# A change to a kernel

A Trainium2 kernel in Tile for eight cores. Each change is traced through the code before it is run; then its result is given, and at the end why.

## The inputs

From the reference program:

~~~python
kernel_name = 'mk_adj_resnorm_d1_adj_r2_a086b0'
_drawn_inputs = setup_float32
def setup_float32(seed: int=0):
    np.random.seed(seed)
    _w = jnp.asarray
    def _rec_inputs():
        import jax
        import jax.numpy as jnp
        _gk = jax.random.key(0)
        x = -0.0005963 + 1.001 * jax.random.normal(jax.random.fold_in(_gk, 1), (2048, 256), jnp.float32)
        _a = jax.random.bernoulli(jax.random.fold_in(_gk, 2), 0.00195312, (2048, 2048))
        _a = jnp.logical_or(_a, jnp.swapaxes(_a, -1, -2))
        _a = jnp.logical_or(_a, jnp.eye(2048, dtype=bool))
        _af = _a.astype(jnp.float32)
        adj = _af
        return (x, adj)
    x, adj = _rec_inputs()
    def _L0_gnn_setup():
        import jax, jax.numpy as jnp
        import numpy as np
        N = 3072
        D_IN = 256
        D_OUT = 256
        DENSITY = 0.005
        key = jax.random.key(0)
        ks = jax.random.split(key, 12)
        x = jax.random.normal(ks[0], (N, D_IN), dtype=jnp.float32)
        adj_a = (jax.random.uniform(ks[1], (N, N)) < DENSITY).astype(jnp.float32)
        adj_b = (jax.random.uniform(ks[2], (N, N)) < DENSITY).astype(jnp.float32)
        W_sa = jax.random.normal(ks[3], (D_IN, D_OUT), dtype=jnp.float32) * (1.414 / np.sqrt(D_IN + D_OUT))
        a_sa = jax.random.normal(ks[4], (1, 2 * D_OUT), dtype=jnp.float32) * (1.414 / np.sqrt(1 + 2 * D_OUT))
        stdv = 1.0 / np.sqrt(D_OUT)
        W_gcnb = jax.random.uniform(ks[5], (D_IN, D_OUT), minval=-stdv, maxval=stdv, dtype=jnp.float32)
        b_gcnb = jax.random.uniform(ks[6], (D_OUT,), minval=-stdv, maxval=stdv, dtype=jnp.float32)
        s = 1.0 / np.sqrt(2 * D_IN)
        Wa = jax.random.uniform(ks[7], (1, 2 * D_IN), minval=-s, maxval=s, dtype=jnp.float32)
        ba = jax.random.uniform(ks[8], (1,), minval=-s, maxval=s, dtype=jnp.float32)
        Wb = jax.random.uniform(ks[9], (1, 2 * D_IN), minval=-s, maxval=s, dtype=jnp.float32)
        bb = jax.random.uniform(ks[10], (1,), minval=-s, maxval=s, dtype=jnp.float32)
        return {'x': x, 'adj_a': adj_a, 'adj_b': adj_b, 'W_sa': W_sa, 'a_sa': a_sa, 'W_gcnb': W_gcnb, 'b_gcnb': b_gcnb, 'Wa': Wa, 'ba': ba, 'Wb': Wb, 'bb': bb}
    _L0_gnn_all = _L0_gnn_setup()
    _L0_gnn_in = {k: v for k, v in _L0_gnn_all.items() if k in ('W_sa', 'a_sa', 'W_gcnb', 'b_gcnb', 'Wa', 'ba', 'Wb', 'bb')}
    del _L0_gnn_all
    return {'x': x, 'adj': adj, 'L0_gnn_W_sa': _L0_gnn_in['W_sa'], 'L0_gnn_a_sa': _L0_gnn_in['a_sa'], 'L0_gnn_W_gcnb': _L0_gnn_in['W_gcnb'], 'L0_gnn_b_gcnb': _L0_gnn_in['b_gcnb'], 'L0_gnn_Wa': _L0_gnn_in['Wa'], 'L0_gnn_ba': _L0_gnn_in['ba'], 'L0_gnn_Wb': _L0_gnn_in['Wb'], 'L0_gnn_bb': _L0_gnn_in['bb']}
def setup_float32(seed=0):
    import zlib
    import numpy as np
    out = dict(_drawn_inputs(seed))
    spreads = {}
    factors = {'L0_gnn_a_sa': 2.97, 'L0_gnn_b_gcnb': 8.0, 'L0_gnn_Wa': 2.918}
    for name, (base, spread) in spreads.items():
        noise = np.random.default_rng([zlib.crc32(name.encode()), seed]).standard_normal(out[name].shape)
        drawn = base * np.exp(spread * noise) if base else spread * noise
        out[name] = jnp.asarray(drawn.astype(out[name].dtype))
    for name, factor in factors.items():
        out[name] = (out[name] * factor).astype(out[name].dtype)
    return out
def setup_inputs():
    return {k: jnp.asarray(v).astype(jnp.bfloat16) for k, v in setup_float32(0).items()}
~~~

## The kernel

This version passes the check below.

~~~python
from concourse import mybir, bass
from concourse.libnrt import (
    PhysicalAddress,
    get_dma_mask_from_physical,
    logical_to_physical_core_id,
)
BF = mybir.dt.bfloat16
F32 = mybir.dt.float32
ALU = mybir.AluOpType
AF = mybir.ActivationFunctionType
ET = mybir.EngineType
G = 4
def input_shard_spec():
    return {"adj": (("core_a", "core_b", "hbm"), None)}
def kernel(tc, ins, outs):
    nc = tc.nc
    x, adj = ins["x"], ins["adj"]
    W_sa, a_sa = ins["L0_gnn_W_sa"], ins["L0_gnn_a_sa"]
    W_g, b_g = ins["L0_gnn_W_gcnb"], ins["L0_gnn_b_gcnb"]
    Wa, ba, Wb, bb = (ins["L0_gnn_" + k] for k in ("Wa", "ba", "Wb", "bb"))
    out = outs[0]
    ov = out.rearrange("(r h p) d -> h p r d", r=8, h=2)
    with (
        tc.sbuf_pool(name="sb", bufs=1) as sb,
        tc.psum_pool(name="ps", bufs=1) as ps,
    ):
        def S(shape, dt, name):
            return sb.tile(shape, dt, name=name)
        def P(shape, dt, name, tag):
            return ps.tile(shape, dt, name=name, tag=tag)
        arow = S([128, 512], BF, "arow")
        wsa = S([128, 2, 256], BF, "wsa")
        xi = S([128, 2, 256], BF, "xi")
        wg = S([128, 2, 256], BF, "wg")
        vrow = S([128, 128], BF, "vrow")
        brow = S([128, 256], BF, "brow")
        bab = S([128, 2], BF, "bab")
        xn = [S([128, G, 256], BF, f"xn{g}") for g in range(4)]
        at = [[S([128, 8, 128], BF, f"at{ic}{h}") for h in range(2)] for ic in range(2)]
        ident = S([128, 128], BF, "ident")
        ones = S([128, 512], BF, "ones")
        dummy = S([128, 1], F32, "dummy")
        mhalf = S([128, 1], F32, "mhalf")
        ev = [S([128, 8, 256], BF, f"ev{h}") for h in range(2)]
        zb = [P([128, 512], F32, f"zb{ic}", f"zb{ic}") for ic in range(2)]
        def x_in(q, g):
            q.dma_start(out=xn[g][:], in_=x[512 * g : 512 * g + 512, :].rearrange("(c p) d -> p c d", p=128))
        with tc.manual_schedule(engines={ET.PE, ET.Activation, ET.DVE, ET.SP, ET.Pool}):
            nc.vector.memset(dummy[:], 0.0)
            pid = nc.scalar.partition_id()
            nc.vector.memset(ones[:], 1.0)
            nc.vector.memset(mhalf[:], -0.5)
            nc.vector.memset(bab[:], 0.0)
            nc.gpsimd.memset(arow[:].bitcast(F32), 0.0)
            nc.gpsimd.memset(vrow[:], 0.0)
            nc.gpsimd.memset(brow[:], 0.0)
            st = [S([128, 9], F32, f"st{ic}") for ic in range(2)]
            for ic in range(2):
                nc.vector.memset(st[ic][:, 6:9], 0.0)
                nc.vector.memset(st[ic][:, 8:9], 256 * 4e-5)
            x_in(nc.sync, 0)
            nc.sync.dma_start(out=arow[0:1, :], in_=a_sa[:, :])
            nc.sync.dma_start(out=wsa[:], in_=W_sa.rearrange("(k p) d -> p k d", p=128))
            nc.scalar.dma_start(out=xi[:], in_=x[bass.ds(pid * 256, 256), :].rearrange("(c p) d -> p c d", p=128))
            nc.scalar.activation(out=dummy[:], in_=dummy[:], func=AF.Exp)
            x_in(nc.scalar, 1)
            for h in range(2):
                for ic in range(2):
                    if ic == 1 and h == 1:
                        x_in(nc.sync, 3)
                    nc.sync.dma_start_transpose(out=at[ic][h][:], in_=adj[128 * ic : 128 * ic + 128, 1024 * h : 1024 * h + 1024])
                if h == 0:
                    x_in(nc.sync, 2)
            nc.sync.dma_start(out=wg[:], in_=W_g.rearrange("(k p) d -> p k d", p=128))
            nc.sync.dma_start(out=bab[0:1, 0:1], in_=ba.rearrange("(o d) -> o d", o=1))
            nc.sync.dma_start(out=bab[0:1, 1:2], in_=bb.rearrange("(o d) -> o d", o=1))
            nc.gpsimd.affine_select(out=ident[:], in_=ones[:, 0:128], pattern=[[1, 128]], base=0,
                                    channel_multiplier=-1, compare_op=ALU.is_equal, fill=0.0)
            for h in range(2):
                nc.vector.memset(ev[h][:].bitcast(F32), 0.0)
            nc.gpsimd.dma_start(out=vrow[0:4, :], in_=Wa.rearrange("o (k p) -> (o k) p", p=128))
            nc.gpsimd.dma_start(out=vrow[4:8, :], in_=Wb.rearrange("o (k p) -> (o k) p", p=128))
            nc.gpsimd.dma_start(out=brow[0:1, :], in_=b_g.rearrange("(o d) -> o d", o=1))
            def warm(n):
                for k in range(n):
                    nc.tensor.matmul(zb[1][:], lhsT=ones[:, 0:128], rhs=ones[:], start=True, stop=True)
            warm(4)
            nc.tensor.matmul(zb[1][:, 0:256], lhsT=ones[:, 0:128], rhs=ones[:, 0:256], start=True, stop=True)
            abc = [P([128, 512], F32, f"abc{v}", t) for v, t in enumerate(("b1", "m"))]
            def abcmm(v):
                nc.tensor.matmul(abc[v][:, 0:256], lhsT=ones[:, 0:128], rhs=arow[:, 256 * v : 256 * v + 256], start=True, stop=True)
            abcmm(1)
            wf = S([128, 4], F32, "wf")
            wc = S([128, 4], BF, "wc")
            def dot(name, a, b, acc):
                junk = S([128, 256], BF, name)
                nc.vector.scalar_tensor_tensor(out=junk[:], in0=a, scalar=1.0, in1=b, op0=ALU.mult, op1=ALU.mult, accum_out=acc)
            def jw(v):
                for k in range(2):
                    dot(f"jw{v}{k}", wsa[:, k, :], abc[v][:, 0:256], wf[:, 2 * v + k : 2 * v + k + 1])
            def wcv(v):
                nc.vector.tensor_scalar(out=wc[:, 2 * v : 2 * v + 2], in0=wf[:, 2 * v : 2 * v + 2], scalar1=[1.0, -0.99][v],
                                        scalar2=None, op0=ALU.mult)
            vc = S([128, 12], BF, "vc")
            vv = vc[:].rearrange("p (g s k) -> p s k g", g=3, s=2)
            x2 = S([128, 2, 256], BF, "x2")
            xT = S([128, 2, 512], BF, "xT")
            nb = [None] * 4
            srv = {g: S([128, G], F32, f"srv{g}") for g in (1, 2, 3)}
            pj = [S([128, G], BF, f"pj{g}") for g in range(4)]
            pf = [S([128, G], F32, f"pf{g}") for g in range(4)]
            xs = [S([128, G, 256], BF, f"xs{g}") for g in range(4)]
            E = [S([128, G, 256], BF, f"E{g}") for g in range(4)]
            mk = [[S([128, 8, 128], BF, f"mk{ic}{h}") for h in range(2)] for ic in range(2)]
            em = [[S([128, G, 128], BF, f"em{ic}{g}") for g in range(4)] for ic in range(2)]
            def srdve(g, lo=0, hi=G):
                s = srv[g]
                for q in range(lo, hi):
                    dot(f"jx{g}{q}", xn[g][:, q, :], wrb[:], s[:, q : q + 1])
                nb[g] = s[:]
            def pexp(g):
                nc.scalar.activation(out=pf[g][:], in_=nb[g], func=AF.Exp, scale=1.0 / 99.0)
            def xscale(g, n=G):
                for q in range(n):
                    nc.gpsimd.tensor_scalar(out=xs[g][:, q, :], in0=xn[g][:, q, :], scalar1=pf[g][:, q : q + 1], scalar2=1.0,
                                            op0=ALU.mult, op1=ALU.mult)
                nc.gpsimd.tensor_copy(out=pj[g][:], in_=pf[g][:])
            def exps(g, lo=0, hi=G):
                for q in range(lo, hi):
                    nc.scalar.activation(out=E[g][:, q, :], in_=sl[:, 0:256], func=AF.Exp, scale=-0.99, bias=nb[g][:, q : q + 1])
            def mask(ic, h):
                nc.vector.tensor_scalar(out=mk[ic][h][:], in0=at[ic][h][:], scalar1=0.0, scalar2=None, op0=ALU.not_equal)
            def emin(ic, g, a=0, b=G):
                lo = 4 * (g % 2)
                nc.vector.tensor_tensor(out=em[ic][g][:, a:b, :], in0=E[g][:, a:b, 128 * ic : 128 * ic + 128],
                                        in1=mk[ic][g // 2][:, lo + a : lo + b, :], op=ALU.min)
            def mzb(ic, g, lo=0, hi=G):
                for q in range(lo, hi):
                    for d in range(2):
                        nc.tensor.matmul(zb[ic][:, 128 * d : 128 * d + 128], lhsT=xn[g][:, q, 128 * d : 128 * d + 128],
                                         rhs=at[ic][g // 2][:, 4 * (g % 2) + q, :],
                                         start=(g == 0 and q == 0 and d == 0), stop=(g == 3 and q == G - 1 and d == 1))
            def mden(ic, g):
                for q in range(G):
                    nc.tensor.matmul(den[ic], lhsT=em[ic][g][:, q, :], rhs=pj[g][:, q : q + 1],
                                     start=(g == 0 and q == 0), stop=(g == 3 and q == G - 1))
            def mza(ic, g, *ds, lo=0, hi=G):
                for q in range(lo, hi):
                    for d in ds:
                        nc.tensor.matmul(za[ic][d], lhsT=xs[g][:, q, 128 * d : 128 * d + 128], rhs=em[ic][g][:, q, :],
                                         start=(g == 0 and q == 0 and (ic == 1 or d == 0)),
                                         stop=(g == 3 and q == G - 1 and (ic == 1 or d == 1)))
            t0 = [P([128, 2, 256], BF, f"xT0p{h}", f"za{h}") for h in range(2)]
            wrb = S([128, 256], BF, "wrb")
            for h in range(2):
                for q in range(2):
                    for d in range(2):
                        nc.tensor.transpose(t0[h][:, d, 128 * q : 128 * q + 128], xn[0][:, 2 * h + q, 128 * d : 128 * d + 128], ident[:])
                nc.scalar.copy(out=xT[:, :, 256 * h : 256 * h + 256], in_=t0[h][:])
                if h == 0:
                    jw(1)
                    abcmm(0)
                    wcv(1)
                    jw(0)
            xtp = P([128, 2, 256], BF, "xtp", "sl")
            for ic in range(2):
                for d in range(2):
                    nc.tensor.transpose(xtp[:, d, 128 * ic : 128 * ic + 128], xi[:, ic, 128 * d : 128 * d + 128], ident[:])
            xiT = S([128, 2, 256], BF, "xiT")
            nc.scalar.copy(out=xiT[:], in_=xtp[:])
            wcv(0)
            nc.gpsimd.tensor_scalar(out=x2[:], in0=xi[:], scalar1=2.0, scalar2=1.0, op0=ALU.mult, op1=ALU.mult)
            nc.gpsimd.tensor_copy(out=vc[:, 10:12], in_=wc[:, 0:2])
            wrp = P([128, 512], F32, "wrp", "b2")
            for k in range(2):
                nc.tensor.matmul(wrp[:, 128 * k : 128 * k + 128], lhsT=wc[:, 2 + k : 3 + k].to_broadcast([128, 128]),
                                 rhs=ident[:], start=(k == 0), stop=(k == 1))
            nc.vector.tensor_copy(out=wrb[:], in_=wrp[:, 0:256])
            mzb(0, 0, 0, 1)
            def zbevac(ic):
                zbT[ic] = S([128, 256], BF, f"zbT{ic}")
                (nc.vector.tensor_copy, nc.scalar.copy)[ic](out=zbT[ic][:], in_=zb[ic][:, 0:256])
            def ownmm():
                for ic in range(2):
                    for d in range(2):
                        nc.tensor.matmul(gpt[:, 3 * ic : 3 * ic + 3], lhsT=xiT[:, d, 128 * ic : 128 * ic + 128],
                                         rhs=vv[:, 1, d, :], start=(ic == 0 and d == 0), stop=False)
            def gatemm():
                for ic in range(2):
                    o = gpt[:, 3 * ic : 3 * ic + 2]
                    nc.tensor.matmul(o, lhsT=ones[:, 0:128], rhs=bab[:], start=False, stop=False)
                    for k in range(2):
                        nc.tensor.matmul(o, lhsT=zbT[ic][:, 128 * k : 128 * k + 128], rhs=vv[:, 0, k, 0:2],
                                         start=False, stop=(ic == 1 and k == 1))
            def gatesc():
                gt = S([128, 4], F32, "gt")
                gv = gpt[:, 0:6].rearrange("p (i c) -> p i c", c=3)
                nc.scalar.activation(out=gt[:].rearrange("p (i c) -> p i c", c=2), in_=gv[:, :, 0:2], func=AF.Tanh, scale=0.5)
                nc.scalar.activation(out=epsc[:], in_=gv[:, :, 2], func=AF.Exp, scale=0.01)
                g = S([128, 4], F32, "gate")
                nc.scalar.activation(out=g[:], in_=gt[:], func=AF.Copy, scale=0.5, bias=0.5)
                for ic in range(2):
                    gate[ic] = g[:, 2 * ic : 2 * ic + 2]
            def obmm(ic):
                for d in range(2):
                    nc.tensor.matmul(ob[ic][:, 0:256], lhsT=zbT[ic][:, 128 * d : 128 * d + 128], rhs=wg[:, d, :],
                                     start=False, stop=(d == 1))
            def srmm(g, t):
                p = P([128, 512], F32, f"sr{g}p", ["m", "za0"][g])
                for q in range(G):
                    for d in range(2):
                        nc.tensor.matmul(p[:, q : q + 1], lhsT=t[:, d, 128 * q : 128 * q + 128], rhs=wc[:, 2 + d : 3 + d],
                                         start=(q == 0 and d == 0), stop=(q == G - 1 and d == 1))
                o = S([128, G], F32, f"nb{g}")
                nb[g] = o[:]
                def fin():
                    nc.scalar.activation(out=pf[g][:], in_=p[:, 0:G], func=AF.Exp, scale=1.0 / 99.0)
                    nc.scalar.copy(out=o[:], in_=p[:, 0:G])
                return fin
            nb0 = srmm(0, xT)
            nb0()
            vps = P([128, 512], F32, "vps", "b1")
            nc.tensor.matmul(vps[:, 0:8], lhsT=vrow[:], rhs=ident[:, 0:8], start=True, stop=True)
            xscale(0)
            nc.vector.tensor_copy(out=vc[:, 0:8], in_=vps[:, 0:8])
            sl = P([128, 512], F32, "sl", "sl")
            mzb(0, 0, 1, 3)
            for d in range(2):
                nc.tensor.matmul(sl[:, 0:256], lhsT=wc[:, d : d + 1].to_broadcast([128, 128]), rhs=xiT[:, d, :],
                                 start=(d == 0), stop=(d == 1))
            exps(0)
            mzb(0, 0, 3, 4)
            mask(0, 0)
            srdve(1)
            mzb(0, 1)
            mzb(1, 0)
            mzb(1, 1)
            zbT, ob, gp, gate, tb, zaT, dn, sa, yn = ({} for _ in range(9))
            for ic in range(2):
                ob[ic] = P([128, 512], F32, f"ob{ic}", ["b2", "b1"][ic])
                nc.tensor.matmul(ob[ic][:, 0:256], lhsT=ones[:, 0:128], rhs=brow[:], start=True, stop=False)
            t2 = P([128, 2, 256], BF, "xT2p", "za1")
            for q in range(2):
                for d in range(2):
                    nc.tensor.transpose(t2[:, d, 128 * q : 128 * q + 128], xn[2][:, 2 + q, 128 * d : 128 * d + 128], ident[:])
            pexp(1)
            xscale(1)
            exps(1, 0, 2)
            xT2 = S([128, 2, 256], BF, "xT2")
            nc.scalar.copy(out=xT2[:], in_=t2[:])
            exps(1, 2, 4)
            emin(0, 0, 0, 2)
            emin(0, 0, 2, 4)
            srdve(2, 0, 2)
            emin(0, 1, 0, 2)
            mask(1, 0)
            emin(1, 0)
            srdve(3, 0, 1)
            emin(0, 1, 2, 4)
            srdve(3, 1, 4)
            zap = [P([128, 512], F32, "za0", "za0")]
            za = [[zap[0][:, 0:128], zap[0][:, 128:256]]]
            mza(0, 0, 0, 1)
            mzb(0, 2)
            mzb(0, 3, 0, 1)
            sr2 = P([128, 512], F32, "sr2p", "za1")
            for q in range(2):
                for d in range(2):
                    nc.tensor.matmul(sr2[:, q : q + 1], lhsT=xT2[:, d, 128 * q : 128 * q + 128], rhs=wc[:, 2 + d : 3 + d],
                                     start=(q == 0 and d == 0), stop=(q == 1 and d == 1))
            nc.scalar.activation(out=pf[2][:, 0:2], in_=srv[2][:, 0:2], func=AF.Exp, scale=1.0 / 99.0)
            nc.scalar.activation(out=pf[2][:, 2:4], in_=sr2[:, 0:2], func=AF.Exp, scale=1.0 / 99.0)
            nc.scalar.copy(out=srv[2][:, 2:4], in_=sr2[:, 0:2])
            nb[2] = srv[2][:]
            xscale(2)
            exps(2, 0, 3)
            mzb(0, 3, 1, 4)
            mza(0, 1, 0, 1, hi=2)
            mzb(1, 2)
            mzb(1, 3)
            exps(2, 3, 4)
            epsc = S([128, 2], F32, "epsc")
            pexp(3)
            exps(3)
            zbevac(1)
            xscale(3)
            denp = P([128, 512], F32, "den1", "sl")
            den = [ob[0][:, 256:257], denp[:, 0:1]]
            zbevac(0)
            mask(0, 1)
            emin(1, 1)
            emin(0, 2)
            zap += [P([128, 512], F32, n, t) for n, t in (("za1", "za1"), ("za2", "m"))]
            za.append([zap[1][:, 0:128], zap[2][:, 0:128]])
            mza(0, 1, 0, 1, lo=2)
            mza(1, 0, 0, 1)
            gpt = P([128, 512], F32, "gp", "zb0")
            ownmm()
            obmm(0)
            mden(0, 0)
            mden(0, 1)
            mza(1, 1, 0, 1, hi=3)
            mza(0, 2, 0, 1)
            mden(0, 2)
            gatemm()
            gatesc()
            emin(0, 3)
            mask(1, 1)
            emin(1, 2)
            emin(1, 3)
            def tbv(ic):
                tb[ic] = S([128, 256], F32, f"tb{ic}")
                nc.scalar.activation(out=tb[ic][:], in_=ob[ic][:, 0:256], func=AF.Copy, scale=gate[ic][:, 1:2])
            def scale_a(ic):
                dn[ic] = S([128, 1], F32, f"dn{ic}")
                nc.vector.scalar_tensor_tensor(out=dn[ic][:], in0=epsc[:, ic : ic + 1], scalar=1e-5, in1=den[ic],
                                               op0=ALU.mult, op1=ALU.add)
                yield
                nc.vector.reciprocal(out=dn[ic][:], in_=dn[ic][:])
                yield
                sa[ic] = S([128, 1], F32, f"sa{ic}")
                nc.vector.tensor_tensor(out=sa[ic][:], in0=dn[ic][:], in1=gate[ic][:, 0:1], op=ALU.mult)
                yield
            def oamm(ic):
                o = P([128, 512], F32, f"oa{ic}", ["zb0", "b2"][ic])
                for d in range(2):
                    nc.tensor.matmul(o[:, 0:256], lhsT=zaT[ic][:, 128 * d : 128 * d + 128], rhs=wsa[:, d, :],
                                     start=(d == 0), stop=(d == 1))
                return o
            def norm(ic, o):
                pre, th, y, mv, rs = (S(sh, dt, f"{n}{ic}") for n, sh, dt in (
                    ("pre", [128, 256], F32), ("th", [128, 256], BF), ("y", [128, 256], BF),
                    ("mv", [128, 2], F32), ("rs", [128, 1], F32)))
                nc.vector.scalar_tensor_tensor(out=pre[:], in0=o[:, 0:256], scalar=sa[ic][:], in1=tb[ic][:],
                                               op0=ALU.mult, op1=ALU.add)
                yield
                nc.scalar.activation(out=th[:], in_=pre[:], func=AF.Tanh, scale=0.5)
                yield
                nc.vector.tensor_tensor(out=y[:], in0=x2[:, ic, :], in1=th[:], op=ALU.add)
                yield
                nc.vector.bn_stats(out=st[ic][:, 0:6], in_=y[:])
                yield
                nc.vector.bn_aggr(out=mv[:], in_=st[ic][:])
                nc.gpsimd.tensor_tensor(out=rs[:], in0=mv[:, 1:2], in1=mhalf[:], op=ALU.pow)
                yield
                yn[ic] = S([128, 256], BF, f"yn{ic}")
                nc.vector.tensor_scalar(out=yn[ic][:], in0=y[:], scalar1=mv[:, 0:1], scalar2=rs[:],
                                        op0=ALU.subtract, op1=ALU.mult)
                yield
            with tc.collective(replica_groups=[list(range(8))], shared_outs=[ev[0][:], ev[1][:]], sems=2) as cc:
                def send(h):
                    for arm in tc.SwitchCoreId([ET.Pool, ET.SP][: h + 1], n=512):
                        rank, node = arm.logical % 8, arm.node_id_4
                        phys = [logical_to_physical_core_id(arm.logical - rank + r, node) for r in range(8)]
                        dst = PhysicalAddress.from_phys(phys[0], node_id=node)
                        masks = [get_dma_mask_from_physical(p, phys[0]) for p in phys]
                        if rank == 0:
                            if h == 0:
                                cc.wait_entry_barrier(synchronizes=[ev[0][:], ev[1][:]])
                            cc.wait_inc(cc.sems[h], sum(bin(m).count("1") for m in masks[1:]), acquire=[ev[h][:]])
                            if h == 1:
                                nc.sync.dma_start(out=ov[0][:, 1:, :], in_=ev[0][:, 1:, :])
                        else:
                            cc.remote_dma(ev[h][:, rank, :], yn[h][:], remote_sem=cc.sems[h], pid=dst.pnc,
                                          routing_id=dst.rid, dma_engine_mask=masks[rank])
                def zacopy(ic):
                    zaT[ic] = S([128, 256], BF, f"zaT{ic}")
                    if ic == 0:
                        nc.scalar.copy(out=zaT[ic][:], in_=zap[0][:, 0:256])
                        yield
                    for d in range(2 * ic):
                        nc.scalar.copy(out=zaT[ic][:, 128 * d : 128 * d + 128], in_=za[ic][d])
                        yield
                mza(0, 3, 0, 1)
                mden(0, 3)
                mza(1, 1, 0, 1, lo=3)
                mza(1, 2, 0, 1, hi=3)
                next(zacopy(0))
                s0, s1 = scale_a(0), scale_a(1)
                for _ in range(3):
                    next(s0)
                tbv(0)
                n0 = norm(0, oamm(0))
                mza(1, 2, 0, 1, lo=3)
                mza(1, 3, 0)
                for g in range(4):
                    mden(1, g)
                mza(1, 3, 1)
                obmm(1)
                next(n0)
                z1 = zacopy(1)
                next(z1)
                next(n0)
                next(z1)
                tbv(1)
                oa1 = oamm(1)
                next(s1)
                next(s1)
                next(n0)
                next(s1)
                next(n0)
                next(n0)
                n1 = norm(1, oa1)
                next(n1)
                next(n1)
                next(n0)
                next(n1)
                nc.scalar.dma_start(out=ov[0][:, 0, :], in_=yn[0][:])
                send(0)
                for _ in range(3):
                    next(n1)
                nc.scalar.dma_start(out=ov[1][:, 0, :], in_=yn[1][:])
                send(1)
            nc.sync.dma_start(out=ov[1][:, 1:, :], in_=ev[1][:, 1:, :])
~~~

## The check

Each version is built for the chip and then run in the instruction-level simulator with its race detector on. The run must end, and the outputs must be finite and agree with the reference within bounds. A version can fail by a data race, a semaphore race, a deadlock, NaN or inf, wrong values, a read of memory that it has not written, or a refusal by the build. The simulator fills memory that was never written with NaN and refuses most reads of bytes that still belong to an earlier tile. Tile gives a tile its slot at its first write; tiles of one tag take their slots in the order in which the code first writes them, while other ready work may be reordered; a deadlock over slots is found when the kernel is built. The race detector takes semaphore waits and drains, with what follows from them, as order. Queue order serves between TensorE's matmuls and transposes, except in the row-tile case below; on another engine it does not order a compute instruction's write after an earlier compute instruction's read, whatever the distance. It also counts as data races, when nothing orders them, two engines on one PSUM bank and 32-partition quadrant, reads included; two matmuls from different row tiles of one tiling mode into one bank and quadrant; and two Pool instructions in which different Q7 cores both read or both write the same 16 partitions, the cores being counted from each operand's start partition. A wait on an engine's compute instruction covers its earlier compute instructions. Most reads of SBUF or PSUM bytes last written under another tensor's name are refused, padding included.

## Change 1, to the kernel above

~~~diff
--- before.py
+++ after.py
@@ -254,8 +254,8 @@
             srdve(2, 0, 2)
             emin(0, 1, 0, 2)
             mask(1, 0)
+            srdve(3, 0, 1)
             emin(1, 0)
-            srdve(3, 0, 1)
             emin(0, 1, 2, 4)
             srdve(3, 1, 4)
             zap = [P([128, 512], F32, "za0", "za0")]
@@ -304,8 +304,8 @@
             mden(0, 2)
             gatemm()
             gatesc()
+            mask(1, 1)
             emin(0, 3)
-            mask(1, 1)
             emin(1, 2)
             emin(1, 3)
             def tbv(ic):
@@ -341,7 +341,7 @@
                 nc.vector.bn_stats(out=st[ic][:, 0:6], in_=y[:])
                 yield
                 nc.vector.bn_aggr(out=mv[:], in_=st[ic][:])
-                nc.gpsimd.tensor_tensor(out=rs[:], in0=mv[:, 1:2], in1=mhalf[:], op=ALU.pow)
+                nc.gpsimd.tensor_scalar(out=rs[:], in0=mv[:, 1:2], scalar1=-0.5, scalar2=None, op0=ALU.pow)
                 yield
                 yn[ic] = S([128, 256], BF, f"yn{ic}")
                 nc.vector.tensor_scalar(out=yn[ic][:], in0=y[:], scalar1=mv[:, 0:1], scalar2=rs[:],
~~~

### Trace

1. Hunks in order.
   - Hunk 1: `srdve(3, 0, 1)` moves ahead of `emin(1, 0)` on DVE. Buffers: `xn3`, `wrb`, `jx30`, `srv3` column 0, against `E0`, `mk10`, `em10`.
   - Hunk 2: `mask(1, 1)` moves ahead of `emin(0, 3)` on DVE. Buffers: `at11`, `mk11`, against `E3`, `mk01`, `em03`.
   - Hunk 3: the Pool power changes from `tensor_tensor` with `mhalf` to `tensor_scalar` with immediate -0.5. Buffers: `mv` column 1 [128,1], `rs` [128,1]; `mhalf` loses its only reader.
   No PSUM tag, explicit semaphore or pool tag is touched.

2. Hunk 1, data. DVE order was `mask(1,0)`, `emin(1,0)`, dot 3/0, `emin(0,1,2,4)`. It becomes `mask(1,0)`, dot 3/0, `emin(1,0)`, `emin(0,1,2,4)`. The dot reads `xn[3][:, 0, :]` and `wrb[:]` and writes `jx30` and `s[:, 0:1]`. `emin(1,0)` has lo = 0, reads `E[0][:, 0:4, 128:256]` and `mk[1][0][:, 0:4, :]`, and writes `em[1][0]`. The two share no byte, so either order gives the same values. Columns 1 to 3 of `srv3` still come from `srdve(3, 1, 4)`, before `pexp(3)` reads all four.

3. Hunk 1, waiting. Can the earlier dot block something that its own input needs? `xn3` is filled by `x_in(nc.sync, 3)`, issued at h = 1, ic = 1. Ahead of it on SP stand `x_in` 0, `arow`, `wsa`, three transposes and `x_in` 2. Their destinations are first-use tiles with names of their own. Only `arow` needs an earlier clear, from `nc.gpsimd.memset(arow[:].bitcast(F32), 0.0)`, which waits on no late DVE work. `wrb` is written by the DVE copy from `wrp`, long before. Nothing upstream needs `em10`; its readers are `mza(1,0)` and `mden(1,0)`, printed much later. No cycle forms.

4. Could slots make a cycle? `jx30`, `srv3` and `em10` are SBUF tiles without a shared tag, from distinct names. The first-write order changes only among these private slots, so no release is awaited.

5. Hunk 2. `mask(1,1)` reads `at[1][1]`, the last transpose, and writes `mk[1][1]`. `emin(0,3)` has lo = 4, reads `E[3][:, 0:4, 0:128]` and `mk[0][1][:, 4:8, :]`. The bytes are disjoint. `emin(1,2)` (lo = 0) and `emin(1,3)` (lo = 4) still follow `mask(1,1)`. Does the `at11` load depend on `em03`? SP issues it straight after `x_in` 3, with no compute input. `mza(1,1)`, `mza(0,2)` and `mden(0,2)` use `em11` and `em02`, produced before both moved lines. `mzb(1,2)` and `mzb(1,3)` only read `at11`, as the mask does, so there is no conflict. Neither moved operation touches PSUM, so no bank pairing changes.

6. Hunk 3, values. `mhalf` was filled by `nc.vector.memset(mhalf[:], -0.5)`, so the old result was variance to the -0.5. The new operation is `mv[:, 1:2]` to `scalar1=-0.5`, with mv as the base and the scalar as the exponent in the first operand position. The result is the same. The epsilon enters earlier, through the `256 * 4e-5` statistic, so the base stays positive. All operands are fp32, and the Trainium skill states that an instruction immediate is fp32 on VectorE.

7. Hunk 3, legality. Pool operands are `mv` and `rs`, both SBUF, so the ban on PSUM for GpSimd does not bite. `nc.gpsimd.tensor_scalar` already occurs in `xscale`, with two operations; `scalar2=None` occurs on DVE in `wcv` and `mask`; `ALU.pow` occurs on Pool in the old line. Is the combination accepted? The Trainium skill does not say which ALU operations Pool's scalar form takes. No printed line contradicts it, but a build refusal remains the small residual risk.

8. Hunk 3, order. `bn_aggr` on DVE writes `mv`, and the Pool operation reads it under the same name, so Tile's tracked dependency still orders them. `rs` is read afterwards by the DVE `tensor_scalar` as `scalar2=rs[:]`, which again waits on Pool. The removed `mhalf` read takes away only a dependency on an early DVE memset, which nothing else relied upon; an unread tile is harmless, as the `junk` outputs are. Every Pool operand starts at partition 0, so each Q7 core keeps its own 16 partitions. For ic = 0 and ic = 1, `mv` and `rs` are separate tiles.

9. Weighing. Both DVE swaps exchange independent work, and the power keeps its base and exponent. The riskiest new access is Pool's `tensor_scalar` reading `mv`; `nc.vector.bn_aggr(out=mv[:], in_=st[ic][:])` supplies those bytes and Tile's dependency orders it. The forecast is a pass, with a refusal of pow in Pool's scalar form as the main alternative.

Verdict before the run: it passes the check (chance of passing: 90 in 100).

### Result

The version was refused by the build.

~~~text
AssertionError: tensor_scalar on nc.gpsimd: op0=pow and op1=bypass must each be one of bypass, add, subtract, mult, max, min, is_equal, is_gt, is_ge, is_le, is_lt, the Pool engine's TENSOR_SCALAR op set (neuron-cc: NCC_IXCG966 "Instruction engine check failed (Pool)"; a bit-vector op pair is a Vector-engine-only form there, NCC_IBIR766). not_equal and the bit-vector ops run on nc.vector.tensor_scalar; divide, pow, mod and abs_max on neither engine's tensor_scalar
~~~

## Trying a fix

Steps 7 and 9 of the trace named this as the residual risk: a refusal of pow in Pool's scalar form. The message confirms it for `nc.gpsimd.tensor_scalar` with op0=pow and op1=bypass, and rules out a move to `nc.vector.tensor_scalar`. Only Pool's `tensor_tensor` with `mhalf` is printed as passing.

~~~diff
--- before.py
+++ after.py
@@ -342,5 +342,5 @@
                 yield
                 nc.vector.bn_aggr(out=mv[:], in_=st[ic][:])
-                nc.gpsimd.tensor_scalar(out=rs[:], in0=mv[:, 1:2], scalar1=-0.5, scalar2=None, op0=ALU.pow)
+                nc.gpsimd.tensor_tensor(out=rs[:], in0=mv[:, 1:2], in1=mhalf[:], op=ALU.pow)
                 yield
                 yn[ic] = S([128, 256], BF, f"yn{ic}")
~~~

The patched line is the form the passing kernel used, and `mhalf` is still allocated and filled with -0.5, so the refusal goes away. Both DVE swaps stay. What the refusal may have hidden is a fault in those swaps: a slot or queue cycle, or a race. The moved dot and mask share no bytes with the `emin` calls they pass, their inputs come from early loads, and no PSUM access changes, so that risk is small. Chance of passing: 95 in 100.

The patched version passed the check.

The run confirms that the refusal is gone and that both DVE swaps pass together with the old power line; neither swap was tested alone, and the patched version was not run on a chip. The patch cures the fault and adds no order that the first kernel lacked, but gives up the third hunk, so `mhalf` stays. The other printed Pool `tensor_scalar` calls use mult and need no mending. The forecast's "their inputs come from early loads" is false of `wrb`: DVE copies it from `wrp`.

## Why change 1 failed

The deciding rule is the build's, known here from the message: both operations of Pool's scalar form must come from a fixed set, and the power is outside it. The assertion is raised while `norm` builds the instruction. Before the change these lines were protected by the instruction form: the power took its exponent from a tensor filled with -0.5, so the scalar set did not apply.

On a chip. The build refuses this version, so no program exists and nothing reaches a chip.

The trace in hindsight. Step 7 is where the forecast went wrong. It asked "Is the combination accepted?" and answered "No printed line contradicts it", thus closing on the absence of a rule. Its evidence did not carry over: `xscale` uses `ALU.mult` twice on Pool, `wcv` and `mask` run on DVE, and the old `ALU.pow` stood in a `tensor_tensor`. None shows pow in a Pool scalar form. Step 9 did name this refusal as the main alternative, yet the verdict put a pass at 90 in 100. It also called Pool's read of `mv` the riskiest new access, but that read was not new: the old `tensor_tensor` on Pool read the same `mv[:, 1:2]`.

The printed code offered a hint and no more: the kernel spends a tile and `nc.vector.memset(mhalf[:], -0.5)` on a constant that an immediate would supply, and its Pool scalar calls use only mult. The allowed set itself is printed nowhere in the code, but it is a real rule of the build that a knowledgeable reader could apply.

Step 6's support from the immediate's dtype is a VectorE statement, applied to a Pool instruction. The conclusion of steps 2 to 5, that the swaps exchange independent work, holds in the code, and the patched version passed with both swaps in place.

To carry over. When a change puts an ALU operation into a `tensor_scalar` on Pool, check that operation against the Pool scalar set itself. By the message, pow is outside it and is refused in VectorE's `tensor_scalar` too. Its use in another instruction form on the same engine proves nothing.
